# A change to a kernel

A Trainium2 kernel in raw Bass. Each change is traced through the code before it is run; then its result is given, and at the end why.

## The inputs

The reference program's inputs, by name, type and shape:

~~~text
x: float32 [50000, 160]
src: int32 [25000]
dst: int32 [25000]
edge_attr_4: float32 [25000, 4]
edge_attr_64: float32 [25000, 64]
node_vec1: float32 [50000, 1]
L0_gnn_Wm_ss: float32 [64, 64]
L0_gnn_Wm_vv: float32 [32, 64]
L0_gnn_Wm_sv: float32 [64, 32]
L0_gnn_Wm_vs: float32 [32, 32]
L0_gnn_Lm_s: float32 [64, 64]
L0_gnn_Lm_v: float32 [32, 32]
L0_gnn_Wu_ss: float32 [64, 64, 64]
L0_gnn_Wu_vv: float32 [32, 32, 64]
L0_gnn_Wu_sv: float32 [64, 32, 32]
L0_gnn_Wu_vs: float32 [32, 64, 32]
L0_gnn_Lu_s: float32 [64, 64]
L0_gnn_Lu_v: float32 [32, 32]
L1_gnn_lin1_ws: float32 [64, 64]
L1_gnn_lin1_wv: float32 [32, 32]
L1_gnn_fc_w1: float32 [64, 64]
L1_gnn_fc_w2: float32 [64, 224]
L1_gnn_sc_ws: float32 [64, 96]
L1_gnn_sc_wv: float32 [32, 32]
L1_gnn_lin2_ws: float32 [96, 96]
L1_gnn_lin2_wv: float32 [128, 32]
~~~

## The kernel

This version passes the check below. Parts that the changes do not touch are left out, as marked.

~~~python
from contextlib import ExitStack
import concourse.bass as bass
from concourse import mybir
import math
P = 125
NP = 128
F32 = mybir.dt.float32
I32 = mybir.dt.int32
ALU = mybir.AluOpType
ACT = mybir.ActivationFunctionType
AX = mybir.AxisListType
S0, V0, D = 64, 32, 160
VD = 3 * V0
# ... lines 14 to 65 left out
def stage_weights(nc, T, W, sem, NT, DR):
    with ExitStack() as ctx, nc.Block() as block:
        loaded, cleared, scaled, eye_added, sel_made, turned, turn_copied, attr_stored, sums_laid = (sem("w_" + n) for n in (
            "loaded", "cleared", "scaled", "eye", "sel_made", "turned", "turn_copied", "attr_stored", "sums_laid"))
# ... lines 70 to 192 left out
        def _(dve):
# ... lines 194 to 202 left out
            dve.wait_ge(scaled, len(scales) + len(moves))
# ... lines 204 to 209 left out
        def _(act):
# ... lines 211 to 214 left out
            for out, ap, c in moves:
                nc.scalar.mul(out, ap, c).then_inc(scaled, 1)
            act.wait_ge(turned, 1)
            for k, (t, n) in enumerate(blocks):
                at = slice(k % 4 * P, (k % 4 + 1) * P)
                nc.scalar.copy(attr[k // 4][0:4 * n, at], ps_attr[k // 4][0:4 * n, at]).then_inc(turn_copied, 1)
            act.wait_ge(turned, 2)
            nc.scalar.copy(T["sum_x"][:, :, :].rearrange("p k w -> p (k w)"), ps_sum[:, 0:64])
            nc.scalar.copy(T["sum_a"][:, :, :].rearrange("p k w -> p (k w)"), ps_sum[:, 64:192]).then_inc(sums_laid, 1)
            act.wait_ge(sums_laid, 1)
            for ap, c in scales:
                nc.scalar.mul(ap, ap, c).then_inc(scaled, 1)
            act.wait_ge(scaled, len(scales) + len(moves))
def stage_nodes0(nc, T, W, sem, N, NT, DR):
# ... lines 229 to 232 left out
    with ExitStack() as ctx:
# ... lines 234 to 266 left out
        with nc.Block() as block:
# ... lines 268 to 308 left out
            def _(dve):
# ... lines 310 to 321 left out
                def scales(turn, b):
# ... lines 323 to 326 left out
                    nc.vector.scalar_tensor_tensor(shift[b][:, :], mv[b][:, :, 0], -1.0, rstd[b][:, :], ALU.mult,
                                                   ALU.mult).then_inc(shift_done, 1)
# ... lines 329 to 353 left out
                in_turns(dve, NRP, CB, (scales, 2, NCH), (stats, 3, NCH), (compare, 0, NRP), (add, 0, NCH), (repeats, -1, NRP))
                dve.wait_ge(rep_done, NRP)
                target = same[0][:, :, :].rearrange("p k q -> p (k q)")[:, 0:2 * NT]
                toward = hit[0][:, :, :].rearrange("p k q -> p (k q)")[:, 0:2 * NT]
                flat = "p k t -> p (k t)"
                nc.vector.tensor_copy(target, T["idx"][:, :, :].rearrange(flat)).then_inc(target_done, 1)
                dve.wait_ge(target_done, 1)
                nc.vector.tensor_scalar(toward, target, -1.0, T["spare"][:, 0:1], ALU.mult, ALU.add).then_inc(target_done, 1)
                dve.wait_ge(target_done, 2)
                nc.vector.tensor_tensor(toward, toward, rep[:, :, :].rearrange(flat), ALU.mult).then_inc(target_done, 1)
                dve.wait_ge(target_done, 3)
                nc.vector.tensor_tensor(T["put"][:, :, :].rearrange(flat), toward, target, ALU.add).then_inc(target_done, 1)
                dve.wait_ge(target_done, 4)
            @block.gpsimd
            def _(pool):
                def mask(turn, b):
                    c = CB * turn + b
                    pool.wait_ge(compared, c + 1)
                    wait_for(pool, rep_done, c - 2, NRP)
                    nc.gpsimd.tensor_tensor(hit[b % 3][:, :, :], same[b % 3][:, :, :], bcast(T["earlier"][:, :], 1, 2 * TPC),
                                            ALU.mult).then_inc(masked, 1)
                def copy_ends(turn, b):
                    c = CB * turn + b
                    pool.wait_ge(h_done, c + 1)
                    wait_for(pool, hT_made, 2 * (c - 1), 2 * NCH)
                    waits_alone(pool, T)
                    nc.gpsimd.tensor_copy(ends[b % 2][:, :, :], ht[b][:, :, 2 * S0:D]).then_inc(ends_copied, 1)
                in_turns(pool, NRP, CB, (mask, 0, NRP), (copy_ends, 2, NCH))
            @block.scalar
            def _(act):
                def root(turn, b):
                    c = CB * turn + b
                    act.wait_ge(var_done, c + 1)
                    if reused(turn):
                        act.wait_ge(rstd_done, c - CB + 1)
                    nc.scalar.activation(std[b][:, :], mv[b][:, :, 1], ACT.Sqrt, bias=T["eps"][:, 0:1]).then_inc(std_done, 1)
                def relu(turn, b):
                    c = CB * turn + b
                    act.wait_ge(shift_done, c + 1)
                    act.wait_ge(h_stored[b], 16 * turn)
                    for r in range(RPC):
                        ins = nc.scalar.activation(ht[b][:, r, :], xt[b][:, r, :], ACT.Relu,
                                                   bias=shift[b][:, r:r + 1], scale=rstd[b][:, r:r + 1])
                    ins.then_inc(h_done, 1)
                def copy(turn, b, h):
                    c = CB * turn + b
                    act.wait_ge(hT_made, 2 * c + h + 1)
                    wait_for(act, lin_made, 4 * (c - 2) + 2 * h + 2, 4 * NCH)
                    nc.scalar.copy(hT[b % 2][h][:, :], ps_h[h][:, 0:4 * NP])
                    nc.scalar.copy(hT_end[b % 2][h][:, :], ps_e[h][:, 0:NP]).then_inc(hT_copied, 1)
                in_turns(act, NCH, CB, (lambda turn, b: copy(turn, b, 0), 1, NCH), (relu, 2, NCH),
                         (lambda turn, b: copy(turn, b, 1), 1, NCH), (root, 3, NCH))
            @block.tensor
            def _(pe):
                def turn_h(turn, b, h):
                    c = CB * turn + b
                    pe.wait_ge(h_done, c + 1)
                    wait_for(pe, hT_copied, 2 * (c - 1) + h + 1, 2 * NCH)
                    for r in range(4):
                        nc.tensor.transpose(ps_h[h][:, r * NP:(r + 1) * NP], ht[b][:, 4 * h + r, 0:2 * S0],
                                            T["ident"][:, :])
                    pe.wait_ge(ends_copied, c + 1)
                    nc.tensor.transpose(ps_e[h][:, 0:NP], ends[b % 2][:, 4 * h:4 * h + 4, :].rearrange("p r d -> p (r d)"),
                                        T["ident"][:, :]).then_inc(hT_made, 1)
                def linear(turn, b, h):
                    c = CB * turn + b
                    pe.wait_ge(hT_copied, 2 * c + h + 1)
                    for q in (2 * h, 2 * h + 1):
                        wait_for(pe, base_added, 4 * (c - 1) + q + 1, 4 * NCH)
                        for r in range(2):
                            m = (2 * q + r) % 4 * NP
                            nc.tensor.matmul(ps_o[q][0:NP, r * D:(r + 1) * D], hT[b % 2][h][:, m:m + NP],
                                             T["w_lin"][:, :], start=(r == 0), stop=False)
                        ends = slice(q % 2 * 2 * VE, (q % 2 + 1) * 2 * VE)
                        nc.tensor.matmul(ps_o[q][0:NP, 0:2 * D].rearrange("p (r d) -> p r d", r=2)[:, :, S0:D],
                                         hT_end[b % 2][h][ends, :],
                                         T["w_lin_end"][ends, :].rearrange("p (r d) -> p r d", r=2),
                                         start=False, stop=True).then_inc(lin_made, 1)
                in_turns(pe, NCH, CB, (lambda turn, b: turn_h(turn, b, 0), 1, NCH), (lambda turn, b: linear(turn, b, 0), 0, NCH),
                         (lambda turn, b: turn_h(turn, b, 1), 1, NCH), (lambda turn, b: linear(turn, b, 1), 0, NCH))
# ... lines 434 to 440 stand in the diff
    NB = {"D": 4, "P": 4}
    LEAD = {"out": -1, "turn": 1, "msg": 1}
    OUT_AFTER = {2: 0, 4: 1, 7: 2, 9: 3}
    TURN_AFTER = {10: 0, 11: 1, 12: 2, 13: 3}
    MSG_AT, P1_USED_AT, P2_AT, ADD_AT = 1, 2, 3, 4
    VV_AT = {0: (0, 1), 1: (2,), 2: (3, 4), 3: (5,), 4: (6, 7), 5: (8,), 6: (9, 10), 7: (11,)}
    RING = [("out", 0), ("out", 1), ("out", 2), ("out", 3), ("turn", 0), ("turn", 1), ("turn", 2), ("turn", 3), ("msg", 0)]
    def ring_at(c, kind, k):
        if isinstance(c, int):
            s, at = c - LEAD[kind], RING.index((kind, k))
            exists = lambda step, part: 0 <= step + LEAD[part[0]] < NG
            return sum(exists(step, part) for step in range(-2, s) for part in RING) + sum(
                exists(s, part) for part in RING[:at])
        first = 1 + LEAD[kind]
        return c * len(RING) + (ring_at(first, kind, k) - first * len(RING))
    def ring_bank(c, b, kind, k):
        if isinstance(c, int):
            return ring_at(c, kind, k) % 2
        return ring_at(2 + b, kind, k) % 2
    def vector_bank(c, b, rest):
        return (ring_bank(c, b, "msg", 0) + 1 - rest) % 2
    ZW = N * AGW // NP // NT
    ag_v = [DR[n][0:N, :].rearrange("n d -> (n d)").rearrange("(p f) -> p f", p=NP) for n in ("agg", "agg_odd")]
    MOST = 1 << 20
    with ExitStack() as ctx:
        def sb(name, shape, dt=F32):
            return ctx.enter_context(nc.sbuf_tensor(name, shape, dt))
        def pb(name):
            return ctx.enter_context(nc.psum_tensor(name, [128, 512], F32))
        rows = [sb(f"e0_rows{b}", [P, TPG, 2, D]) for b in range(2)]
        vec, twin = sb("e0_vec", [P, TPG, 2, VD]), sb("e0_twin", [P, TPG, 2, S0])
        sT = [sb(f"e0_sT{b}", [2 * S0, GE]) for b in range(2)]
        xT_v, aT_v = sb("e0_xT_v", [VD, GE]), sb("e0_aT_v", [VD, GE])
        hT_s, hT_v = sb("e0_hT_s", [2 * S0, GE]), sb("e0_hT_v", [VD, GE])
        far_v, dir_v, turn_v = sb("e0_far_v", [VD, GE]), sb("e0_dir_v", [VD, GE]), sb("e0_turn_v", [VD, GE])
        dist, dirs = sb("e0_dist", [2 * S0, GE]), sb("e0_dirs", [VD, GE])
        x_s, a_s = sb("e0_x_s", [128, 4, GE]), sb("e0_a_s", [128, 8, GE])
        x_v, a_v = sb("e0_x_v", [128, 3, 2, GE]), sb("e0_a_v", [128, 3, 4, GE])
        duo = {e: [sb(f"e0_duo{e}{k}", [128, 2, GE]) for k in range(NB[e])] for e in "DP"}
        prod = [sb(f"e0_prod{k}", [128, 3, GE]) for k in range(3)]
        sums, uT_v = sb("e0_sums", [128, GE]), sb("e0_uT_v", [VD, GE])
        upd, total = sb("e0_upd", [P, TPG, D]), sb("e0_total", [P, TPG, X1W])
        src_rows, same = sb("e0_src_rows", [NP, TPG, P], I32), sb("e0_same", [P, TPG, P])
        ends = [sb(f"e0_ends{b}", [P, 2, TPG], I32) for b in range(2)]
        put = sb("e0_put", [P, TPG], I32)
        zero = sb("e0_zero", [NP, ZW])
        ps_ring = [pb(f"e0_ps_ring{k}") for k in range(2)]
        ps_y = [pb(f"e0_ps_y{k}") for k in range(4)]
        ps_u, ps_r = pb("e0_ps_u"), pb("e0_ps_r")
        gathered = [sem(f"e0_gathered{b}") for b in range(2)]
        (rows_loaded, attr_loaded, ends_copied, put_copied, vec_copied, ring_made, ring_freed, scaled, p1_made, p1_used,
         p2_made, msg_made, made_d, made_p, duo_summed, y_made, y_used, y_summed, u_copied, r_copied, same_made, added,
         zeroed, agg_cleared, stored, scalar_spread, vector_spread) = (
            sem("e0_" + n) for n in (
                "rows_loaded", "attr_loaded", "ends_copied", "put_copied", "vec_copied", "ring_made", "ring_freed", "scaled",
                "p1_made", "p1_used", "p2_made", "msg_made", "made_d", "made_p", "duo_summed", "y_made", "y_used", "y_summed",
                "u_copied", "r_copied", "same_made", "added", "zeroed", "agg_cleared", "stored",
                "scalar_spread", "vector_spread"))
        made = {"D": made_d, "P": made_p}
        def pipeline(eng, step):
            def steps(turn, b):
                def group(lead):
                    c = 2 * turn + b + lead
                    if isinstance(c, int) and not 0 <= c < NG:
                        return None
                    return c, (b + lead) % 2
                step(group(-1), group(0), group(1), group(2))
            for s in range(-2, 4):
                steps(s // 2, s % 2)
            with eng.Fori(2, NG // 2 - 1) as turn:
                steps(turn, 0)
                steps(turn, 1)
            for s in range(NG - 2, NG + 1):
                steps(s // 2, s % 2)
        def duo_buffer(eng, c, q):
            e = BOTH[q]
            n = OF[e].index(q)
            same_buffer = [k for k in range(len(OF[e])) if k % NB[e] == n % NB[e]]
            if n >= NB[e]:
                wait_for(eng, duo_summed, c * len(BOTH) + OF[e][n - NB[e]] + 1, MOST)
# ... lines 521 to 523 left out
        with nc.Block() as block:
            @block.sync
            def _(sp):
                def attributes(c, b):
                    wait_for(sp, p1_used, c, NG)
                    at = bass.ds(c * GE, GE)
                    for i in range(3):
                        sp.dma_start(dirs[i * V0:(i + 1) * V0, :],
                                     DR["ea_t"][i, at].partition_broadcast(V0)).then_inc(attr_loaded, 16)
                    sp.dma_start(dist[:, :], DR["ea_t"][3, at].partition_broadcast(2 * S0)).then_inc(attr_loaded, 16)
                def rows_of(c, b):
                    wait_for(sp, same_made, c, NG)
                    sp.dma_start(src_rows[:, :, :].rearrange("p t q -> p (t q)"),
                                 W["src_rows"][bass.ds(c * GE, GE)].partition_broadcast(NP)).then_inc(rows_loaded, 16)
# ... lines 538 to 541 left out
                def store_x(c, b):
                    sp.wait_ge(ring_freed, ring_at(c, "turn", 1) + 1)
# ... lines 544 to 546 left out
                    wait_for(sp, vector_spread, 288 * (c - 1), MOST)
                    waits_alone(sp, T)
                    sp.dma_start(DR["x_s"][b], sT[b][0:S0, :]).then_inc(stored, 16)
                    sp.dma_start(DR["x_v"][b], xT_v[:, :]).then_inc(stored, 16)
# ... lines 551 to 559 left out
                def store_a_s(c, b):
                    sp.wait_ge(ring_freed, ring_at(c, "msg", 0) + 1)
                    waits_alone(sp, T)
                    sp.dma_start(DR["a_s"][b], sT[b][S0:2 * S0, :]).then_inc(stored, 16)
# ... lines 564 to 572 left out
                def spread_x_v(c, b, k):
# ... lines 574 to 576 left out
                        wait_for(sp, made_p, c * len(OF["P"]), MOST)
                        waits_alone(sp, T)
                    wait_for(sp, y_used, 16 * (c - 1) + 8 * k + 8, MOST)
                    waits_alone(sp, T)
                    for i in range(3):
                        at = 32 * i + 16 * k
                        sp.dma_start(x_v[:, i, k, :], bcast(DR["x_v"][b, at:at + 16, :], 1, 8)).then_inc(vector_spread, 16)
                def spread_a_v(c, b, j):
                    wait_for(sp, y_used, 16 * (c - 1) + 4 * j + 4, MOST)
                    waits_alone(sp, T)
                    if j == 0:
                        sp.wait_ge(stored, 64 * c + 64)
                        waits_alone(sp, T)
                    for i in range(3):
                        at = 32 * i + 8 * j
                        sp.dma_start(a_v[:, i, j, :], bcast(DR["a_v"][b, at:at + 8, :], 0, 16)).then_inc(vector_spread, 16)
                def step(o, c, n, n2):
                    if n:
                        attributes(*n)
                    if c:
                        spread_x_v(*c, 1)
                        spread_a_v(*c, 3)
                        clear(*c)
                    if c:
                        rows_of(*c)
                    if n:
                        store_x(*n)
                        spread_x_s(*n)
                        store_a_s(*n)
                        spread_a_s(*n)
                        store_a_v(*n)
                        spread_x_v(*n, 0)
                        for j in range(3):
                            spread_a_v(*n, j)
                sp.wait_ge(zeroed, 2)
                pipeline(sp, step)
                sp.wait_ge(agg_cleared, 32 * NT)
            @block.gpsimd
            def _(pool):
                def indices(c, b):
                    wait_for(pool, ring_made, ring_at(c - 2, "turn", 3) + 1 if not isinstance(c, int) or c >= 2 else 0, MOST)
                    wait_for(pool, vec_copied, c - 1, NG)
                    waits_alone(pool, T)
                    nc.gpsimd.tensor_copy(ends[b][:, :, :], T["idx"][:, :, bass.ds(c * TPG, TPG)]).then_inc(ends_copied, 1)
                    pool.wait_ge(ends_copied, c + 1)
                    waits_alone(pool, T)
                def gather(c, b, j):
                    pool.indirect_dma_start(rows[b][:, j, 0, :], None, DR["h0"],
                                            bass.IndirectOffsetOnAxis(ends[b][:, 0, j:j + 1], 0)).then_inc(gathered[b], 16)
                    pool.indirect_dma_start(rows[b][:, j, 1, :], None, DR["h0"],
                                            bass.IndirectOffsetOnAxis(ends[b][:, 1, j:j + 1], 0)).then_inc(gathered[b], 16)
                def pairs_scalar(c, b, q):
                    if OF["P"][0] == q:
                        pool.wait_ge(scalar_spread, 192 * (c + 1))
                    out = duo_buffer(pool, c, q)
                    k, m = q // 4, q % 4
                    nc.gpsimd.tensor_tensor(out[:, :, :], bcast(x_s[:, k, :], 1, 2), a_s[:, 2 * m:2 * m + 2, :],
                                            ALU.mult).then_inc(made_p, 1)
                def pairs_vector(c, b, q):
                    if OF["P"][NS["P"]] == len(SS) + q:
                        pool.wait_ge(vector_spread, 288 * (c + 1))
                    out = duo_buffer(pool, c, len(SS) + q)
                    i, k, m = q // 4, q % 4 // 2, q % 2
                    nc.gpsimd.tensor_tensor(out[:, :, :], bcast(x_v[:, i, k, :], 1, 2), a_v[:, i, 2 * m:2 * m + 2, :],
                                            ALU.mult).then_inc(made_p, 1)
                def targets(c, b):
                    wait_for(pool, added, 16 * TPG * c, MOST)
                    waits_alone(pool, T)
                    nc.gpsimd.tensor_copy(put[:, :], T["put"][:, 0, bass.ds(c * TPG, TPG)]).then_inc(put_copied, 1)
                    pool.wait_ge(put_copied, c + 1)
                def scatter(c, b, j):
                    pool.wait_ge(ring_freed, ring_at(c, "out", 2 + j // 2) + 1)
                    wait_for(pool, added, 16 * (TPG * c + j), MOST)
                    waits_alone(pool, T)
                    pool.indirect_dma_start(DR["x1"], bass.IndirectOffsetOnAxis(put[:, j:j + 1], 0),
                                            total[:, j, :], None, compute_op=ALU.add).then_inc(added, 16)
                def step(o, c, n, n2):
                    if n2:
                        indices(*n2)
                        for j in range(TPG):
# ... lines 657 to 671 stand in the diff
                nc.gpsimd.memset(total[:, :, :], 0.0).then_inc(zeroed, 1)
                pool.wait_ge(zeroed, 2)
                pipeline(pool, step)
                pool.wait_ge(added, 16 * NT)
            @block.vector
            def _(dve):
                def compare(c, b):
                    dve.wait_ge(rows_loaded, 16 * (c + 1))
                    mine = T["idx"][:, 0, bass.ds(c * TPG, TPG)]
                    nc.vector.tensor_tensor(same[:, :, :], src_rows[0:P, :, :], bcast(mine, 2, P),
                                            ALU.is_equal).then_inc(same_made, 1)
                def pairs_scalar(c, b, q):
                    if OF["D"][0] == q:
                        dve.wait_ge(scalar_spread, 192 * (c + 1))
                    out = duo_buffer(dve, c, q)
                    k, m = q // 4, q % 4
                    nc.vector.tensor_tensor(out[:, :, :], bcast(x_s[:, k, :], 1, 2), a_s[:, 2 * m:2 * m + 2, :],
                                            ALU.mult).then_inc(made_d, 1)
                def pairs_vector(c, b, q):
                    if OF["D"][NS["D"]] == len(SS) + q:
                        dve.wait_ge(vector_spread, 288 * (c + 1))
                    out = duo_buffer(dve, c, len(SS) + q)
                    i, k, m = q // 4, q % 4 // 2, q % 2
# ... lines 695 to 706 stand in the diff
                def add_message(c, b):
# ... lines 708 to 713 stand in the diff
                    by = a_v[:, :, a // 2, :] if y % 2 == 0 else x_v[:, :, a // 4, :]
                    nc.vector.tensor_tensor(prod[y % 3][:, :, :], bcast(w, 1, 3), by, ALU.mult).then_inc(y_used, 1)
                def step(o, c, n, n2):
                    if o:
                        compare(*o)
                    if c:
                        for q in range(len(SS)):
                            if SS[q] == "D":
                                pairs_scalar(*c, q)
                    if n:
                        scale(*n)
                    for a in range(8):
                        for q in VV_AT.get(a, ()):
                            if c and VV[q] == "D":
                                pairs_vector(*c, q)
                        if n and a == P1_USED_AT:
                            turn_message(*n)
                        if n and a == ADD_AT:
                            add_message(*n)
                        if c:
                            weigh(*c, 2 * a)
                            weigh(*c, 2 * a + 1)
                nc.vector.memset(zero[:, :], 0.0).then_inc(zeroed, 1)
                pipeline(dve, step)
            @block.scalar
            def _(act):
                def made_in(c, b, kind, k):
                    act.wait_ge(ring_made, ring_at(c, kind, k) + 1)
                    return ps_ring[ring_bank(c, b, kind, k)]
                def order_vec(c, b):
                    act.wait_ge(gathered[b], 64 * (c + 2 - b))
                    nc.scalar.copy(twin[:, :, :, :], bcast(rows[b][:, :, 1, 0:S0], 2, 2))
                    nc.scalar.copy(vec[:, :, :, :].rearrange("p t k (i u) -> p (t k) i u", i=3),
                                   rows[b][:, :, :, S0:D].rearrange("p t k (u i) -> p (t k) i u", i=3)).then_inc(vec_copied, 1)
                def copy_turned(c, b, k):
# ... lines 749 to 756 stand in the diff
                def copy_sums(c, b):
                    act.wait_ge(duo_summed, (c + 1) * len(BOTH))
                    nc.scalar.copy(sums[:, :], ps_u[:, 0:GE]).then_inc(u_copied, 1)
                def copy_vector_sums(c, b):
                    act.wait_ge(y_summed, 16 * (c + 1))
                    nc.scalar.copy(uT_v[:, :], ps_r[0:VD, 0:GE]).then_inc(r_copied, 1)
                def copy_out(c, b, k):
                    x = made_in(c, b, "out", k)
                    h = slice(k % 2 * 2, k % 2 * 2 + 2)
                    if k >= 2:
                        wait_for(act, added, 16 * (TPG * (c - 1) + 2 * (k - 1)), MOST)
                    out = upd[:, h, :] if k < 2 else total[:, h, 0:D]
                    nc.scalar.copy(out, x[0:P, 0:2 * D].rearrange("p (t d) -> p t d", t=2)).then_inc(ring_freed, 1)
                def step(o, c, n, n2):
                    if o:
                        copy_vector_sums(*o)
                    for q in range(len(SS)):
                        if q in OUT_AFTER and o:
                            copy_out(*o, OUT_AFTER[q])
                        if q == 8 and n:
                            order_vec(*n)
                        if q in TURN_AFTER and n:
                            copy_turned(*n, TURN_AFTER[q])
                    if n:
                        copy_message(*n)
                    if c:
                        copy_sums(*c)
                act.wait_ge(zeroed, 2)
                pipeline(act, step)
            @block.tensor
            def _(pe):
                eye = T["ident"][0:P, 0:P]
                def free_in(c, b, kind, k):
                    wait_for(pe, ring_freed, ring_at(c, kind, k) - 1, MOST)
                    return ps_ring[ring_bank(c, b, kind, k)]
                def sum_duo(c, b, q):
                    e = BOTH[q]
                    if q == 0:
                        wait_for(pe, u_copied, c, NG)
                    pe.wait_ge(made[e], c * len(OF[e]) + OF[e].index(q) + 1)
                    x = duo[e][OF[e].index(q) % NB[e]]
                    if q < len(SS):
                        first = 2 * q
                    else:
                        v = q - len(SS)
                        first = 32 + 4 * (v % 4 // 2) + 2 * (v % 2)
                    for n in range(2):
                        half = slice(n * S0, (n + 1) * S0)
                        ins = nc.tensor.matmul(ps_u[half, 0:GE], T["w_pair"][:, first + n, :], x[:, n, :],
                                               start=(q == 0), stop=(q == len(BOTH) - 1))
                    ins.then_inc(duo_summed, 1)
                def turn(c, b, k):
                    if k == 0:
                        pe.wait_ge(vec_copied, c + 1)
                    if k < 2:
                        wait_for(pe, (p1_used, msg_made)[k], c, NG)
                    x = free_in(c, b, "turn", k)
                    waits_alone(pe, T)
                    for j in range(TPG):
                        if k % 2:
                            ins = nc.tensor.transpose(x[0:VD, j * P:(j + 1) * P], vec[:, j, k // 2, :], eye)
                        elif k:
                            ins = nc.tensor.transpose(x[0:2 * S0, j * P:(j + 1) * P],
                                                      twin[:, j, :, :].rearrange("p k u -> p (k u)"), eye)
                        else:
                            ins = nc.tensor.transpose(x[0:S0, j * P:(j + 1) * P], rows[b][:, j, 0, 0:S0], eye)
                    ins.then_inc(ring_made, 1)
                def message(c, b):
                    pe.wait_ge(scaled, c + 1)
                    x = free_in(c, b, "msg", 0)
                    waits_alone(pe, T)
                    ws, wv = T["w_msg_s"], T["w_msg_v"]
                    nc.tensor.matmul(x[S0:2 * S0, 0:GE], ws[:, 0:S0], hT_s[:, :], start=True, stop=False)
                    nc.tensor.matmul(x[S0:2 * S0, 0:GE], wv[:, 0:S0], dir_v[:, :], start=False, stop=True).then_inc(ring_made, 1)
                    pe.wait_ge(ring_freed, ring_at(c, "msg", 0))
                    nc.tensor.matmul(ps_ring[vector_bank(c, b, 0)][0:VD, 0:GE], ws[0:S0, S0:S0 + VD], hT_s[0:S0, :], start=True,
                                     stop=True).then_inc(p1_made, 1)
                def message_rest(c, b):
                    pe.wait_ge(p1_used, c + 1)
                    pe.wait_ge(ring_freed, ring_at(c, "msg", 0) + 1)
                    x, wv = ps_ring[vector_bank(c, b, 1)], T["w_msg_v"]
                    nc.tensor.matmul(x[0:VD, 0:GE], wv[:, S0:S0 + VD], far_v[:, :], start=True, stop=False)
                    nc.tensor.matmul(x[0:VD, 0:GE], wv[:, S0 + VD:S0 + 2 * VD], hT_v[:, :], start=False,
                                     stop=True).then_inc(p2_made, 1)
                def vector_weights(c, b, a):
                    wait_for(pe, y_used, 16 * c + 2 * a - 2, MOST)
                    for y, part in ((2 * a, slice(0, S0)), (2 * a + 1, slice(S0, 2 * S0))):
                        nc.tensor.matmul(ps_y[y % 4][:, 0:GE], T["w_vec"][part, a, :], sT[b][part, :], start=True,
                                         stop=True).then_inc(y_made, 1)
                def sum_vector(c, b, y):
# ... lines 847 to 851 left out
                    for i in range(3):
                        ins = nc.tensor.matmul(ps_r[32 * i:32 * i + 32, 0:GE], w, prod[y % 3][:, i, :], start=(y == 0),
# ... lines 854 to 867 left out
                def sum_tiles(c, b, k):
                    if k == 2:
                        pe.wait_ge(same_made, c + 1)
                    pe.wait_ge(ring_freed, ring_at(c, "out", k - 2) + 1)
# ... lines 872 to 876 left out
                def step(o, c, n, n2):
                    for q in range(len(SS)):
# ... lines 879 to 889 left out
                    for a in range(8):
                        if c and a < 7:
                            vector_weights(*c, a + 1)
                        for q in VV_AT.get(a, ()):
                            if c:
                                sum_duo(*c, len(SS) + q)
# ... lines 896 to 906 left out
def stage_edges1(nc, T, W, sem, NT, DR):
    NGR = NT // TPG
    es_v = W["edge_attr_64"].rearrange("(p t) c -> p (t c)", p=P)
    with ExitStack() as ctx:
# ... lines 911 to 929 left out
        hT_s = sb("e1_hT_s", [2 * S0, 2 * P])
        hT_v = sb("e1_hT_v", [VD, TPG * P])
# ... lines 932 to 964 left out
        with nc.Block() as block:
# ... lines 966 to 978 left out
            def _(pool):
# ... lines 980 to 991 left out
                def scatter(turn, b, j):
                    g = GB * turn + b
                    if j == 0:
                        nc.gpsimd.tensor_copy(put[b][:, :], T["put"][:, 1, bass.ds(g * TPG, TPG)]).then_inc(put_copied, 1)
                        pool.wait_ge(put_copied, g + 1)
                        pool.wait_ge(total_copied, g + 1)
                    odd = j % 2
                    pool.wait_ge(added[odd], 16 * (g * (TPG // 2) + j // 2))
                    waits_alone(pool, T)
                    pool.indirect_dma_start(DR["agg_odd" if odd else "agg"],
                                            bass.IndirectOffsetOnAxis(put[b][:, j:j + 1], 0),
                                            total[b][:, j, :], None, compute_op=ALU.add).then_inc(added[odd], 16)
                in_turns(pool, NGR, GB, *(part for j in range(TPG) for part in (
                    (lambda turn, b, j=j: scatter(turn, b, j), -2, NGR),
# ... lines 1006 to 1009 left out
            def _(dve):
# ... lines 1011 to 1021 left out
                def scales(turn, b):
# ... lines 1023 to 1026 left out
                    nc.vector.scalar_tensor_tensor(shift[b][:, :], mv[b][:, :, 0], -1.0, rstd[b][:, :], ALU.mult,
                                                   ALU.mult).then_inc(shift_done, 1)
                def attributes(turn, b):
# ... lines 1030 to 1032 left out
                    nc.vector.tensor_tensor(ea[b][:, :, 0:4], att, a.broadcast_to([P, TPG, 4]), ALU.mult)
                    nc.vector.tensor_tensor(ea[b][:, :, 4:6], att[:, :, 1:3], a.broadcast_to([P, TPG, 2]),
                                            ALU.mult).then_inc(ea_done, 1)
# ... lines 1036 to 1043 left out
                def silu(turn, b):
# ... lines 1045 to 1047 left out
                    nc.vector.tensor_tensor(hid[:, :], ps_hid[:, 0:2 * P], sig[:, :], ALU.mult).then_inc(silu_done, 1)
                def messages(turn, b):
# ... lines 1050 to 1059 left out
                    tt(ws[:, :, :, :], f[:, :, 0:128].rearrange("p t (k c) -> p t k c", k=2),
                       bcast(hs[b][:, :, :], 2, 2), ALU.mult).then_inc(mid_step, 1)
                    tt(w3e[:, :, :], f[:, :, 128:160], e0.broadcast_to([P, TPG, V0]), ALU.mult).then_inc(mid_step, 1)
                    tt(dots[:, :, :, :], v[:, :, 0:3, :], bcast(e1, 3, V0), ALU.mult).then_inc(mid_step, 1)
                    tt(cr1[:, :, :, :], v[:, :, 1:4, :], bcast(ea[b][:, :, 3:6], 3, V0), ALU.mult).then_inc(mid_step, 1)
                    tt(cr2[:, :, :, :], v[:, :, 2:5, :], bcast(ea[b][:, :, 2:5], 3, V0), ALU.mult).then_inc(mid_step, 1)
                    dve.wait_ge(mid_step, MID * g + 1)
                    tt(mid_s[:, :, 0:64], ws[:, :, 0, :], e0.broadcast_to([P, TPG, 64]), ALU.mult).then_inc(mid_step, 1)
                    tt(mid_v[:, :, :, 0:64], bcast(ws[:, :, 1, :], 2, 3), bcast(e1, 3, 64), ALU.mult).then_inc(mid_step, 1)
                    dve.wait_ge(mid_step, MID * g + 5)
                    tt(mid_v[:, :, :, 64:96], v[:, :, 0:3, :], bcast(w3e[:, :, :], 2, 3), ALU.mult).then_inc(mid_step, 1)
# ... lines 1071 to 1075 left out
                    tt(mid_v[:, :, :, 96:128], cr1[:, :, :, :], bcast(f[:, :, 192:224], 2, 3), ALU.mult).then_inc(mid_step, 1)
                    tt(mid_s[:, :, 64:96], dot[:, :, :], f[:, :, 160:192], ALU.mult).then_inc(mid_done, 1)
                in_turns(dve, NGR, GB, (scales, 3, NGR), (attributes, 3, NGR), (stats, 4, NGR), (compare, 1, NGR), (messages, 0, NGR), (silu, 2, NGR))
            @block.scalar
            def _(act):
# ... lines 1081 to 1103 left out
                def copy_es(turn, b):
# ... lines 1105 to 1107 left out
                    nc.scalar.copy(esT[:, :], ps_esT[:, 0:2 * P]).then_inc(es_copied, 1)
# ... lines 1109 to 1113 left out
                def copy_h1(turn, b):
# ... lines 1115 to 1117 left out
                    nc.scalar.copy(hT_s[:, :], ps_hT_s[:, 0:2 * P])
                    nc.scalar.copy(hT_v[:, :], ps_hT_v[0:VD, 0:TPG * P]).then_inc(h1_copied, 1)
                def copy_products(turn, b):
# ... lines 1121 to 1124 left out
                    for k in range(2):
                        ins = nc.scalar.copy(fc[b][:, k:TPG:2, :],
# ... lines 1127 to 1129 left out
                    for k in range(2):
                        o = ps_lin[k][0:P, 0:2 * D].rearrange("p (t c) -> p t c", t=2)
                        t2 = slice(k, TPG, 2)
                        nc.scalar.copy(hs[b][:, t2, :], o[:, :, 0:S0])
                        nc.scalar.copy(hv[b][:, t2, 0:3, :], o[:, :, S0:D].rearrange("p t (i c) -> p t i c", i=3))
                        ins = nc.scalar.copy(hv[b][:, t2, 3:5, :],
                                             o[:, :, S0:S0 + 64].rearrange("p t (i c) -> p t i c", i=2))
                    ins.then_inc(lin_copied, 1)
                def copy_sums(turn, b):
# ... lines 1139 to 1141 left out
                    nc.scalar.copy(mT_s[:, :], ps_mid_s[0:96, 0:TPG * P])
                    for i in range(3):
                        ins = nc.scalar.copy(mT_v[:, i, :], ps_mid_v[i][:, 0:TPG * P])
                    ins.then_inc(sums_copied, 1)
                def copy_total(turn, b):
# ... lines 1147 to 1151 left out
                    for k in range(2):
                        ins = nc.scalar.copy(total[b][:, 2 * k:2 * k + 2, :],
# ... lines 1154 to 1158 left out
            def _(pe):
# ... lines 1160 to 1191 left out
                def products(turn, b):
# ... lines 1193 to 1202 left out
                    for j in range(TPG):
                        half, cols = half_of(j)
                        o, at = ps_lin[j % 2], j // 2 * D
                        nc.tensor.matmul(o[0:P, at:at + S0], hT_s[half, cols], T["w_in_s"][half, :], start=True, stop=True)
                    for j in range(TPG):
                        o, at = ps_lin[j % 2], j // 2 * D
                        ins = nc.tensor.matmul(o[0:P, at + S0:at + D], hT_v[:, j * P:(j + 1) * P], T["w_in_v"][:, :],
# ... lines 1210 to 1240 left out
def stage_nodes1(nc, T, W, sem, N, DR, out):
# ... lines 1242 to 1244 left out
    with ExitStack() as ctx:
# ... lines 1246 to 1272 left out
        with nc.Block() as block:
# ... lines 1274 to 1297 left out
            def _(dve):
# ... lines 1299 to 1309 left out
                def scales(turn, b):
# ... lines 1311 to 1314 left out
                    for r in range(DVE_ROWS, RPC):
                        ins = nc.vector.tensor_scalar(shift[b][:, r:r + 1], mv[b][:, r, 0:1], rstd[b][:, r:r + 1], -1.0,
                                                      ALU.mult, ALU.mult)
                    ins.then_inc(shift_done, 1)
                def normalise(turn, b):
# ... lines 1320 to 1322 left out
                    for r in range(DVE_ROWS):
                        ins = nc.vector.tensor_scalar(ht[b][:, r, :], xt[b][:, r, 0:D], mv[b][:, r, 0:1],
                                                      rstd[b][:, r:r + 1], ALU.subtract, ALU.mult)
# ... lines 1326 to 1335 left out
                def apply_gate(turn, b):
                    c = CB * turn + b
                    dve.wait_ge(gate_done, c + 1)
                    nc.vector.tensor_tensor(ht[b][:, :, 0:64], pre[b][:, :, 0:64], gate[:, :, 0:64], ALU.mult)
                    nc.vector.tensor_tensor(ht[b][:, :, 64:160].rearrange("p r (w i) -> p r w i", i=3),
                                            pre[b][:, :, 96:192].rearrange("p r (i w) -> p r w i", i=3),
                                            bcast(gate[:, :, 64:96], 3, 3), ALU.mult).then_inc(gated, 1)
# ... lines 1343 to 1345 left out
            def _(pool):
                def scale(turn, b):
                    c = CB * turn + b
                    pool.wait_ge(pre_added, 4 * (c + 1))
                    nc.gpsimd.tensor_tensor(pre[b][:, :, :], pre[b][:, :, :],
                                            xt[b][:, :, D:D + 1].broadcast_to([NP, RPC, AGW]), ALU.mult).then_inc(pre_scaled, 1)
# ... lines 1352 to 1365 left out
            def _(act):
# ... lines 1367 to 1380 left out
                def copy(turn, b, h):
                    c = CB * turn + b
                    act.wait_ge(hT_made, 2 * c + h + 1)
                    wait_for(act, sc_made, 4 * (c - 2) + 2 * h + 2, 4 * NCH)
                    nc.scalar.activation(hT[b % 2][h][:, :], ps_h[h][:, 0:4 * NP], ACT.Relu)
                    nc.scalar.activation(hT_end[b % 2][h][:, :], ps_e[h][:, 0:NP], ACT.Relu).then_inc(hT_copied, 1)
# ... lines 1387 to 1391 left out
                in_turns(act, NCH, CB, (lambda turn, b: copy(turn, b, 0), 1, NCH), (sigmoid, -1, NCH),
                         (lambda turn, b: copy(turn, b, 1), 1, NCH), (relu, 2, NCH), (root, 3, NCH))
# ... lines 1394 to 1482 left out
~~~

## The check

Each version is built for the chip and then run in the instruction-level simulator with its race detector on. The run must end, and the outputs must be finite and agree with the reference within bounds. A version can fail by a data race, a semaphore race, a deadlock, NaN or inf, wrong values, a read of memory that it has not written, or a refusal by the build. The simulator fills memory that was never written with NaN and refuses most reads of bytes that still belong to an earlier tile.

## Change 1, to the kernel above

~~~diff
--- before.py
+++ after.py
@@ -434,7 +434,7 @@
 def stage_edges0(nc, T, W, sem, N, NT, DR):
     NG = NT // TPG
     GE = TPG * P
-    SS, VV = "PPPPDDDDDDDDDDDD", "PDPPDPPDPPDP"
+    SS, VV = "PPPPDDDDDDDDDDDD", "PPDPPDPPDPPD"
     BOTH = SS + VV
     OF = {e: [q for q, x in enumerate(BOTH) if x == e] for e in "DP"}
     NS = {e: SS.count(e) for e in "DP"}
@@ -657,15 +657,14 @@
                             gather(*n2, j)
                     if o:
                         targets(*o)
-                        scatter(*o, 0)
                     j = 0
                     for q in range(len(VV)):
                         if VV[q] == "P":
                             if c:
                                 pairs_vector(*c, q)
                             j += 1
-                            if o and j in (2, 4, 6):
-                                scatter(*o, j // 2)
+                            if o and j in (2, 4, 6, 8):
+                                scatter(*o, j // 2 - 1)
                     for q in range(len(SS)):
                         if n and SS[q] == "P":
                             pairs_scalar(*n, q)
@@ -695,12 +694,13 @@
                     nc.vector.tensor_tensor(out[:, :, :], bcast(x_v[:, i, k, :], 1, 2), a_v[:, i, 2 * m:2 * m + 2, :],
                                             ALU.mult).then_inc(made_d, 1)
                 def scale(c, b):
+                    turned_s, turned_v = (ps_ring[ring_bank(c, b, "turn", k)] for k in (2, 3))
+                    dve.wait_ge(attr_loaded, 64 * (c + 1))
+                    dve.wait_ge(ring_freed, ring_at(c, "turn", 2) + 1)
+                    nc.vector.tensor_tensor(hT_s[S0:2 * S0, :], turned_s[S0:2 * S0, 0:GE], dist[S0:2 * S0, :], ALU.mult)
                     dve.wait_ge(ring_freed, ring_at(c, "turn", 3) + 1)
-                    dve.wait_ge(attr_loaded, 64 * (c + 1))
-                    far_s = hT_s[S0:2 * S0, :]
-                    nc.vector.tensor_tensor(far_s, far_s, dist[S0:2 * S0, :], ALU.mult)
-                    nc.vector.tensor_tensor(far_v[:, :], hT_v[:, :], dist[0:VD, :], ALU.mult)
-                    nc.vector.tensor_tensor(dir_v[:, :], hT_v[:, :], dirs[:, :], ALU.mult).then_inc(scaled, 1)
+                    nc.vector.tensor_tensor(far_v[:, :], turned_v[0:VD, 0:GE], dist[0:VD, :], ALU.mult)
+                    nc.vector.tensor_tensor(dir_v[:, :], turned_v[0:VD, 0:GE], dirs[:, :], ALU.mult).then_inc(scaled, 1)
                 def turn_message(c, b):
                     dve.wait_ge(p1_made, c + 1)
                     nc.vector.tensor_tensor(turn_v[:, :], ps_ring[vector_bank(c, b, 0)][0:VD, 0:GE], dirs[:, :], ALU.mult).then_inc(p1_used, 1)
@@ -708,6 +708,8 @@
                     dve.wait_ge(p2_made, c + 1)
                     nc.vector.tensor_tensor(aT_v[:, :], ps_ring[vector_bank(c, b, 1)][0:VD, 0:GE], turn_v[:, :], ALU.add).then_inc(msg_made, 1)
                 def weigh(c, b, y):
+                    if y == 0:
+                        dve.wait_ge(vector_spread, 288 * (c + 1))
                     dve.wait_ge(y_made, 16 * c + y + 1)
                     wait_for(dve, y_summed, 16 * c + max(0, y - 2), MOST)
                     a, w = y // 2, ps_y[y % 4][:, 0:GE]
@@ -749,8 +751,8 @@
                     x = made_in(c, b, "turn", k)
                     if k == 0:
                         wait_for(act, y_made, 16 * (c - 1), MOST)
-                    out = (sT[b][0:S0, :], xT_v[:, :], hT_s[:, :], hT_v[:, :])[k]
-                    nc.scalar.copy(out, x[0:(S0, VD, 2 * S0, VD)[k], 0:GE]).then_inc(ring_freed, 1)
+                    out = (sT[b][0:S0, :], xT_v[:, :], hT_s[0:S0, :], hT_v[:, :])[k]
+                    nc.scalar.copy(out, x[0:(VD if k % 2 else S0), 0:GE]).then_inc(ring_freed, 1)
                 def copy_message(c, b):
                     x = made_in(c, b, "msg", 0)
                     nc.scalar.copy(sT[b][S0:2 * S0, :], x[S0:2 * S0, 0:GE]).then_inc(ring_freed, 1)
~~~

### Trace

1. The diff, hunk by hunk.
 - `VV` moves its D entries from q = 1, 4, 7, 10 to q = 2, 5, 8, 11. It touches `OF`, the `duo` slots, `made_d`, `made_p` and the engine that reads each `x_v`/`a_v` slice.
 - GpSimd scatters move from (at once, j = 2, 4, 6) to j = 2, 4, 6, 8. They touch `total`, `put`, `added`.
 - `scale` reads the two `ps_ring` banks of turns 2 and 3 instead of `hT_s[64:128]` and `hT_v`. It waits on `attr_loaded`, then on `ring_freed` twice.
 - `weigh` gains a wait on `vector_spread` at y == 0.
 - `copy_turned` k = 2 copies partitions 0 to 63 only.

2. Counts under the new `VV`. "PPDPPDPPDPPD" has 8 P and 4 D, as before. `OF["P"]` = 0..3, 16, 17, 19, 20, 22, 23, 25, 26 (12 entries). `OF["D"]` = 4..15, 18, 21, 24, 27 (16 entries). The first vector P is still q = 0. The first vector D is `OF["D"][12]` = 18, q = 2, which `VV_AT` places at a = 1. Both engines find their first entry by formula, so the guards move with the string.

3. Does a read of `a_v` or `x_v` now precede its guard? Vector runs `weigh(c, 0)` and `weigh(c, 1)` at a = 0, formerly behind the pair of q = 1 with its `vector_spread` wait. The new `dve.wait_ge(vector_spread, 288 * (c + 1))` at y == 0 takes that place. The count is 6 transfers of `x_v` plus 12 of `a_v`, 18 × 16 = 288. Group 0 waits for 288, group 5 for 1728. The value is the full total, as the Trainium skill's DMA page requires. The opening closes.

4. Can the next group's spread overwrite a slice that a later D pair still reads? With i = q//4, k = q%4//2, m = q%2, the D reads are now:
 - q = 2 (a = 1): `x_v[:,0,1]`, `a_v` j 0, 1
 - q = 5 (a = 3): `x_v[:,1,0]`, j 2, 3
 - q = 8 (a = 5): `x_v[:,2,0]`, j 0, 1
 - q = 11 (a = 7): `x_v[:,2,1]`, j 2, 3
 `spread_x_v(n, 0)` waits for `y_used` 16(c-1)+8, which covers only a ≤ 3, so `y_used` alone does not cover q = 8 at a = 5. The passing version had the same exposure: its last D, q = 10 at a = 6, read `a_v[:,2,0:2]`, whose refill for j = 0 and 1 is gated by `y_used` at 4 and 8 only. The other printed gate, `stored`, reaches Vector through `msg_made` at a = 4 at the latest. Its safety therefore needed a wait covering the last D product. The unprinted lines 574 to 576 sit in the block that also waits `made_p, c * len(OF["P"])`. The deciding line is left out. A gate that covered the sixteenth D product before also covers it now, since the count of 16 is unchanged. No printed line fails here.

5. Vector's q = 11 falls at a = 7, before `weigh` of 14 and 15, so `spread_x_v(c, 1)` and `spread_a_v(c, 3)`, gated on all 16 `y_used`, follow it by Vector order.

6. Does the reordering close a cycle? TensorE sums `VV_AT[a]` at a, and Vector makes the same q at the same a before `weigh(2a)`. D item 12 (q = 18) needs `duo_summed` past 12, a scalar sum; items 13 to 15 need sums 13 to 15. None needs a later Vector step. GpSimd item 11 (26) needs the sum of 20, at a = 2. Its next-group scalars need the sums of 22, 23, 25, 26, all issued by a = 6. Lines 521 to 523 are left out, but `same_buffer` is computed from `OF`. No cycle shows.

7. Scatters: j reaches 8, giving `scatter` 0, 1, 2, 3, each once. `j += 1` stands outside `if c`, so the final step with only `o` also issues all four. The `added` thresholds 16(4c+j) keep their order. `targets` still precedes them. ScalarE's `copy_out` for k = 2 in group o waits for `added` 16(4(o-1)+2), and k = 3 for 16(4(o-1)+4), both from the previous group's scatters, issued a step earlier. So delaying scatter 0 behind two pairs waits on nothing that needs it. This part is sound.

8. `scale`, data. The k = 2 transposes of `twin` write `x[0:128]`, four blocks of 125 columns, 500 of 512. ScalarE's copy of k = 2 increments `ring_freed`, and it first waited for `ring_made` of that item. Vector waiting for `ring_at(c,"turn",2)+1` thus follows both writer and ScalarE reader. Turn 3 is likewise complete before `turned_v[0:96]`. All producers of `ring_freed` are ScalarE copies in one order, so each threshold names one item.

9. Can TensorE refill a bank while Vector reads, now that `ring_freed` has already risen? Let turn 2 be ring item r. Turn 3 is r+1, in the other bank. The message is r+2, in turn 2's bank, and `free_in` alone would admit it at `ring_freed` r+1. However, `message` begins with `pe.wait_ge(scaled, c + 1)`, incremented by the last of the three Vector products. The vector part goes to `vector_bank(c, b, 0)`, turn 3's bank, later in the same function. Both refills are held.

10. Bank collisions: the Trainium skill's PSUM page makes two engines on one bank and quadrant an error, reads included. While Vector reads turn 2's bank, ScalarE copies turn 3 from the other. Vector enters turn 3's bank only after that copy's increment, and ScalarE's next ring read is the message, after `scaled`. No shared access appears.

11. `hT_s` is now written in two halves: ScalarE [0:64], Vector [64:128]. Is group c-1's message still reading the upper half? Vector waits for the turn 2 copy of c, which follows that transpose, which follows message c-1 in ring order. Matmuls complete in program order, so the old reads are over. For the new reads, `scaled` follows Vector's waits on both ScalarE copies. `hT_v` is still copied for `message_rest`.

12. Operands: each product has one PSUM input, within the one-tensor limit. Partitions start at 64 with 64, or 0 with 0. The output is SBUF fp32. `ring_bank` with symbolic c uses 2+b, the same call ScalarE makes. `copy_turned` sizes become 64, 96, 64, 96, matching the outputs.

13. Weighing. The riskiest new access is Vector's PSUM read after `ring_freed` has advertised the bank; `pe.wait_ge(scaled, c + 1)` in `message` closes it. The remaining doubt is the unprinted gate in `spread_x_v` against q = 8. The old pattern needed that gate to cover all D products. The forecast is a pass.

Verdict before the run: it passes the check (chance of passing: 85 in 100).

### Result

The version passed the check. It also gave the right result on a Trainium2 chip.

## Why change 1 passed

A near version failed with a data race:

~~~text
RaceCondition: Single-core race (core 0)
READ(e0_a_v) without proper synchronization with prior op WRITE(e0_a_v) that updates e0_vector_spread to 14176, but this READ only waited on e0_vector_spread >= 14112. The prior op is SDMA packets on HWDGE queue of SP (qSPDynamicHW) engines 0,1,2,3,4,5,6,7,8,9,10,11,12,13,14,15 (#2627 on engine 0).
Prior Instruction I-3835 :  SP DMACopy out=[dt.float32@e0_a_v_set:[[6000, 128], [1, 1], [1, 500]]] in=[dt.float32@a_v_set+48000:[[0, 16], [500, 8], [1, 500]]] queue=qSPDynamicHW mode=Copy oob_is_err=True cce_op=AluOpType.bypass single_packet=False ant_dge_precooked=False  update:S[e0_vector_spread]+=16
[cut]
~~~

From that version to this one:

~~~diff
--- before.py
+++ after.py
@@ -709,4 +709,6 @@
                     nc.vector.tensor_tensor(aT_v[:, :], ps_ring[vector_bank(c, b, 1)][0:VD, 0:GE], turn_v[:, :], ALU.add).then_inc(msg_made, 1)
                 def weigh(c, b, y):
+                    if y == 0:
+                        dve.wait_ge(vector_spread, 288 * (c + 1))
                     dve.wait_ge(y_made, 16 * c + y + 1)
                     wait_for(dve, y_summed, 16 * c + max(0, y - 2), MOST)
~~~

The place that could break most easily is `weigh(c, 0)`, which reads `a_v[:, :, 0, :]`. In the old string q = 1 was "D", so at a = 0 `pairs_vector` ran its `vector_spread` wait before the first `weigh`. Now the first vector D is q = 2, at a = 1, after `weigh` has run for y = 0 and 1. The line `dve.wait_ge(vector_spread, 288 * (c + 1))` under `if y == 0:` restores the order.

The near version lacks exactly those two lines. Its READ had waited only for 14112 = 288 × 49, the total that group 48 waits for. The blamed SP write raises the count to 14176, which is 64 more: the fourth transfer of group 49. Three `x_v` transfers with k = 0 come first, so the fourth is `a_v` with i = 0, j = 0. The source offset 48000 = 96 × 500 fits b = 1. The message names the array but not the reading instruction; `weigh(49, 0)` is the likely one. The new wait asks for 14400 there.

The deciding rule comes from the message and the Trainium skill's DMA page: landed data is known from the full completion count, here 18 × 16 = 288 per group. The PSUM reads in `scale` are held by `pe.wait_ge(scaled, c + 1)` in `message`. The chip run also gave the right result.

The trace in hindsight. Step 3 decided it: it found that `weigh` at y = 0 and 1 now precedes Vector's first guard, and closed that with the added wait. The near version's race is this same opening. Recounted, the 6 `x_v` and 12 `a_v` transfers give 288, and the D and P lists, duo slots, scatter counts and ring thresholds all hold. Step 4 rested on the left-out lines 574 to 576 for the refill behind q = 8, and step 6 partly on lines 521 to 523. The pass shows the checker found no race or deadlock there, but does not show what those lines say. Step 13 ranked the PSUM reads as riskiest, while the near version's run failed at the read that step 3 had examined.

To carry over. When work is moved between engines by a string or table, check which later reads on the same engine relied on the moved item's semaphore wait, and that a wait for the full DMA count still precedes the first of them.
